# A change to a kernel

A Trainium2 kernel in raw Bass. Each change is traced through the code before it is run; then its result is given, and at the end why.

## The inputs

From the reference program:

~~~python
kernel_name = 'mk_pixart_seq_d1_seqx_r2_338e10'
~~~

The reference program's inputs, by name, type and shape:

~~~text
x: float32 [1, 4096, 512]
ctx_1024: float32 [1, 3202, 512]
cond_1024: float32 [1, 512]
L0_xcond_Wq: float32 [512, 512]
L0_xcond_bq: float32 [512]
L0_xcond_Wkv: float32 [512, 1024]
L0_xcond_bkv: float32 [1024]
L0_xcond_Wp: float32 [512, 512]
L0_xcond_bp: float32 [512]
L0_xcond_Wss_q: float32 [512, 1024]
L0_xcond_bss_q: float32 [1024]
L0_xcond_Wss_kv: float32 [512, 1024]
L0_xcond_bss_kv: float32 [1024]
~~~

## The kernel

This version passes the check below. Parts that the changes do not touch are left out, as marked.

~~~python
from contextlib import ExitStack
import concourse.bass as bass
# ... lines 3 to 9 stand in the diff
AX_X = mybir.AxisListType.X
RMAX = bass.bass_isa.ReduceOp.max
ds = bass.ds
EPS = 1e-5
NH = 16
SHIFT_OK_SUM = 1e25
SHIFT_OK_RECIP = 1e20
def cross_attention(nc, x, ctx, cond, Wq, bq, Wkv, bkv, Wp, bp, Wss_q, bss_q, Wss_kv, bss_kv, out):
    _, LQ, H = x.shape
    LKV = ctx.shape[1]
    DH = H // NH
    FT = H // P
    HG = P // DH
    NG = NH // HG
    QB = 512
    NB = LQ // QB
    TPB = QB // P
    NT = LKV // P
    TAIL = LKV - NT * P
    CT = 5
    NC = NT // CT
    KB = -(-LKV // QB)
    KP = KB * QB
    RING = 3
    PR = 5
    ADDS = NT - 1
    LAST = NG - 1
# ... lines 37 to 48 stand in the diff
    o_dram = nc.dram_tensor("o_sums", [H, LQ], F32).ap()
    l_dram = nc.dram_tensor("l_sums", [NH, LQ], F32).ap()
    r_dram = nc.dram_tensor("l_recip", [NH, LQ], F32).ap()
    START = 64
# ... lines 53 to 61 left out
    def prologue():
        with ExitStack() as st:
            def sb(name, shape, dt=F32):
                return st.enter_context(nc.sbuf_tensor(name, shape, dt))
            def sem(name):
                return st.enter_context(nc.semaphore(name))
            ident = sb("ident", [P, P])
# ... lines 69 to 81 left out
            bq_c = sb("bq_c", [P, FT])
            bk_c = sb("bk_c", [P, FT])
            bv0_b = sb("bv0_b", [P, TPB, P])
            bp_b = sb("bp_b", [P, H])
# ... lines 86 to 93 stand in the diff
            aggr = sb("aggr", [P, TPB, 2])
# ... lines 95 to 97 left out
            bank = st.enter_context(nc.psum_tensor("bank", [P, 8, 512], F32))
            consts = sem("consts")
# ... lines 100 to 107 left out
            ss_cols = sem("ss_cols")
# ... lines 109 to 115 stand in the diff
            sp_carrier = sem("sp_carrier_p")
            stat_step = sem("stat_step")
            h_ready = sem("h_ready")
# ... lines 119 to 139 stand in the diff
                    return (self.n - NB) * QB if self.kv else self.n * QB
            N_ALL = NB + KB
# ... lines 142 to 157 left out
            with nc.Block() as block:
                @block.sync
                def _(sp):
# ... lines 161 to 167 left out
                    for w, weight in enumerate((Wss_q, Wss_kv)):
# ... lines 169 to 171 left out
                        if w == 0:
                            sp.dma_start(bp_b[:, :], bp.rearrange("(a n) -> a n", a=1)
                                         .broadcast_to([P, H])).then_inc(bp_in, 16)
                        first_load(w)
                    for b in blocks(sp):
                        cols = ds(b.token0(), QB)
                        if b.kv:
# ... lines 179 to 196 stand in the diff
                @block.gpsimd
                def _(pool):
                    raise_to_start(pool, from_start)
                    nc.gpsimd.memset(ident[:, :], 0.0).then_inc(consts, 1)
# ... lines 201 to 229 left out
                def _(pe):
# ... lines 231 to 258 left out
                    for b in blocks(pe):
                        if ahead(b, 1):
                            transposes(ahead(b, 1))
# ... lines 262 to 274 stand in the diff
                                                      start=(k == 0), stop=(k == FT - 1))
                            mm.then_inc(proj_done, 1)
                            for j in range(TPB):
                                for k in range(FT):
                                    mm = nc.tensor.matmul(bank[:, 5 + 2 * b.par, j * P:(j + 1) * P],
# ... lines 280 to 283 left out
                def _(act):
# ... lines 285 to 317 left out
                    for b in blocks(act):
                        if ahead(b, 1):
# ... lines 320 to 332 stand in the diff
                    nc.vector.tensor_scalar_add(silu_d[:, :], silu_e[:, :], 1.0).then_inc(silu_step, 1)
# ... lines 334 to 381 left out
                    nc.vector.tensor_scalar_add(mod[:, :, 0:FT], cols[:, :, 0:FT], 1.0)
                    nc.vector.tensor_copy(mod[:, :, FT:2 * FT], cols[:, :, FT:2 * FT]).then_inc(mod_ready, 1)
                    scale(Blk(0, 1, False))
                    for b in blocks(dve):
# ... lines 386 to 397 stand in the diff
                            nc.vector.tensor_tensor(vs[:, :, :].rearrange("p j f -> p (j f)"), bank[:, 5 + 2 * b.par, :],
                                                    bv0_b[:, :, :].rearrange("p j f -> p (j f)"),
                                                    ALU.add).then_inc(v_ready, 1)
    def attention_and_check():
        with ExitStack() as st:
            def sb(name, shape, dt=F32):
# ... lines 404 to 414 stand in the diff
            acc2 = sb("acc2", [P, HG, QB])
            o_sb = sb("o_sb", [P, QB])
            l_sb = sb("l_sb", [P, QB])
            ones = sb("ones", [P, DH])
            ones_blk = sb("ones_blk", [TAIL * HG, P])
            zero_bias = sb("zero_bias", [P, 1])
            s_max = sb("s_max", [P, 1])
# ... lines 422 to 427 left out
            W5 = H * 4
            work = sb("work", [P, 5 * W5])
            xt = work[:, 0:W5].rearrange("p (t q) -> p t q", t=FT)
            wk = work[:, W5:W5 + H].rearrange("p (t n) -> p t n", t=FT)
# ... lines 432 to 448 stand in the diff
            ring = st.enter_context(nc.psum_tensor("ring", [P, 2 * RING, 512], F32))
            o_ps = st.enter_context(nc.psum_tensor("o_ps", [P, 512], F32))
            l_ps = st.enter_context(nc.psum_tensor("l_ps", [P, 512], F32))
            consts = sem("consts_a")
            fills = sem("fills")
            exact_consts = sem("exact_consts")
            k_in = [sem(f"k_in{c}") for c in range(NC)]
            tail_in = sem("tail_in")
            q_in = [sem(f"q_in{i}") for i in range(2)]
# ... lines 458 to 470 stand in the diff
            m_rows = sem("m_rows")
# ... lines 472 to 489 left out
            l_taken = sem("l_taken")
            group_max = sem("group_max")
            rows_taken = sem("rows_taken")
# ... lines 493 to 499 stand in the diff
            on_ready = sem("on_ready")
# ... lines 501 to 507 stand in the diff
            AT_Y = (0, 9, 14, 19)
            AT_SAMPLE = 18
            class Unit:
                def __init__(self, G, half, par):
                    self.G, self.par = G, par
                    self.b = 2 * half + par
                    self.u = G * NB + self.b
                    self.use = G * (NB // 2) + half
                    self.starts_group = isinstance(half, int) and half == 0 and par == 0
# ... lines 517 to 520 left out
            def scores_done(U, n):
# ... lines 522 to 550 stand in the diff
                sp.wait_ge(o_taken, START + U.u + 1)
                sp.dma_start(o_dram[ds(g * P, P), ds(U.b * QB, QB)], o_sb[:, :]).then_inc(o_out, 16)
            def store_l(sp, g, U):
                sp.wait_ge(l_taken, START + U.u + 1)
# ... lines 555 to 565 left out
            class Task:
                def __init__(self, g, b):
                    self.g, self.b = g, b
                    self.t = g * KB + b
            def load_xt(sp, T):
                sp.wait_ge(kv_ready, START + 2 * T.t)
                sp.sem_inc(sp_carrier, 1)
                sp.dma_start(xt, xt_dram[:, ds(T.b * QB, QB)].rearrange("(t p) q -> p t q", p=P)).then_inc(xt_in, 16)
# ... lines 574 to 582 stand in the diff
                sp.wait_ge(v_done, START + T.t + 1)
                sp.dma_start(v_dram[cols, rows].rearrange("(j p) f -> p j f", p=P), v_st).then_inc(v_out, 16)
            def load_xy(sp, b, half):
                sp.wait_ge(y_out[half], START + 16 * b)
# ... lines 587 to 613 left out
            def transfers(sp):
                load_q(sp, 0, Unit(0, 0, 0))
                load_keys(sp, 0, 0, [0])
                for g in groups(sp):
# ... lines 618 to 628 left out
                    def unit(U, prev, nxt):
                        load_q(sp, g, nxt)
                        load_xt(sp, Task(g, U.b))
                        store_o(sp, g, prev)
                        store_v(sp, Task(g, prev.b))
                        store_l(sp, g, prev)
                        store_k(sp, Task(g, U.b))
                    with sp.Fori(1, NB // 2) as half:
                        unit(Unit(g, half - 1, 1), Unit(g, half - 1, 0), Unit(g, half, 0))
                        unit(Unit(g, half, 0), Unit(g, half - 1, 1), Unit(g, half, 1))
                    load_q(sp, g + 1, Unit(g + 1, 0, 0))
# ... lines 640 to 646 stand in the diff
                load_tail(sp, LAST, LAST)
# ... lines 648 to 709 left out
            def sample_maxima(pool):
                with pool.Fori(0, NG) as G:
                    pool.wait_ge(sample_max, G + 1)
# ... lines 713 to 749 stand in the diff
                    if t == 0:
                        pe.wait_ge(o_taken, START + U.u)
                    for h in range(HG):
                        cols = slice(h * DH, (h + 1) * DH)
# ... lines 754 to 760 left out
                def denominators(U, steps=(0, 1)):
                    for step in steps:
# ... lines 763 to 768 left out
                        else:
                            nc.tensor.matmul(l_ps[:, :], ones_blk[:, :], pt_tail[U.par][:, :], start=False, stop=True,
# ... lines 771 to 795 stand in the diff
                        pe.wait_ge(task_w_in, TASK_W * (T.g + 1))
                        pe.wait_ge(xt_in, 16 * (T.t + 1))
                        pe.wait_ge(l_taken, START + T.g * NB + T.b)
                    if half in (0, 1):
                        cols = slice(half * QB // 2, (half + 1) * QB // 2)
                        mm = nc.tensor.matmul(l_ps[:, cols], wk[:, k, :], xt[:, k, cols],
                                              start=(k == 0), stop=(k == FT - 1))
# ... lines 803 to 809 stand in the diff
                            mm = nc.tensor.matmul(l_ps[:, j * P:(j + 1) * P], xt[:, k, j * P:(j + 1) * P], wv[:, k, :],
                                                  start=(k == 0), stop=(k == FT - 1))
                            if i == FT * TPB - 1:
                                mm.then_inc(kv_ready, 1)
                def output_step(b, j, g, bank):
                    if g == 0:
                        if b == 0 and j == 0:
                            pe.wait_ge(wp_in, 16)
                        pe.wait_ge(on_ready, START + b + 1)
                    divided = o_in if b == NB - 1 else on
                    mm = nc.tensor.matmul(bank, divided[:, g, j * P:(j + 1) * P], wp[:, g, :],
                                          start=(g == 0), stop=(g == NG - 1))
# ... lines 822 to 852 stand in the diff
                    with pe.Fori(0, NG) as g:
                        with pe.Fori(0, NB // 2) as half:
# ... lines 855 to 868 stand in the diff
                            denominators(Unit(g - 1, NB // 2 - 1, 1), [t - AT_L])
                        project(Task(g, 0), t)
# ... lines 871 to 878 left out
                    def last_side(t):
                        if t == AT_L:
# ... lines 881 to 888 stand in the diff
                        unit(U[1], U[2], side_of(U[1], U[0]))
                        unit(U[2], U[3], side_of(U[2], U[1]))
                    unit(Unit(g, NB // 2 - 1, 1), Unit(g + 1, 0, 0), last_side)
# ... lines 892 to 917 left out
            def act_run(act, exact):
# ... lines 919 to 927 left out
                def unit(U, side):
                    for t in range(NT):
                        act.wait_ge(pv_done, START + NT * U.u + t - PR + 1)
                        if t < PR:
                            act.wait_ge(p_added, START + ADDS * (U.u - 1) + add_of(t + NT - PR))
                        else:
                            act.wait_ge(p_added, START + ADDS * U.u + add_of(t - PR))
                        for pair in range(2):
                            n = 2 * t + pair
                            act.wait_ge(s_ready, scores_done(U, n))
                            bank = 2 * (n % RING)
                            nc.scalar.activation(pt[t % PR][:, 2 * pair:2 * pair + 2, :], ring[:, bank:bank + 2, :],
                                                 ACT.Exp, scale=SCALE, bias=bias[:, :]).then_inc(e_done, 1)
                        side(t)
                    act.wait_ge(s_ready, scores_done(U, ITEMS - 1))
                    rows = TAIL * HG
                    nc.scalar.activation(pt_tail[U.par][:, :], ring[0:rows, 2 * ((ITEMS - 1) % RING), :],
                                         ACT.Exp, scale=SCALE, bias=bias[0:rows, :]).then_inc(e_done, 1)
                def new_shift(G):
                    if not (isinstance(G, int) and G == 0):
                        act.wait_ge(e_done, G * NB * ITEMS)
# ... lines 949 to 958 stand in the diff
                            for par in range(2):
                                U = Unit(g + NG, half, par)
                                unit(U, lambda t: None)
# ... lines 962 to 964 left out
                def side_of(prev, T, at_l=AT_L + 3):
                    def side(t):
                        if prev is not None and t == 0:
                            take_o(prev)
# ... lines 969 to 975 stand in the diff
                    before = None if isinstance(g, int) else Unit(g - 1, NB // 2 - 1, 1)
                    unit(Unit(g, 0, 0), side_of(before, Task(g, 0)))
# ... lines 978 to 989 left out
            def dve_run(dve, exact):
                def unit(U, side):
                    sums = (acc[U.par], acc2)
                    for t in [1] + list(range(3, NT)):
                        k = add_of(t)
                        dve.wait_ge(e_done, scores_done(U, 2 * t + 1))
                        if k == 1:
                            dve.wait_ge(l_ready, START + U.u - 1)
                        elif k == 2:
                            dve.wait_ge(p_added, START + ADDS * U.u)
                        else:
                            dve.wait_ge(p_added, START + ADDS * U.u + k - 2)
                        a = sums[(k - 1) % 2]
                        nc.vector.tensor_tensor(a[:, :, :], (pt[t - 1] if k <= 2 else a)[:, :, :], pt[t % PR][:, :, :],
                                                ALU.add).then_inc(p_added, 1)
                        side(t)
# ... lines 1006 to 1019 stand in the diff
                    nc.vector.tensor_tensor(v_st, l_ps[:, :].rearrange("p (j n) -> p j n", j=TPB), bv_b,
                                            ALU.add).then_inc(v_done, 1)
# ... lines 1022 to 1042 left out
                def row_maxima(v):
                    for hs in range(HG * TPB):
                        for part in range(3):
                            dve.wait_ge(rows_ready, 3 * (HG * TPB * v + hs) + part + 1)
                            src = o_ps[:, 0:P + TAIL] if part == 2 else \
                                ring[:, 3 * part:3 * part + 3, :].rearrange("p b n -> p (b n)")
                            nc.vector.reduce_max(m_part[:, hs, part:part + 1], src, AX_X).then_inc(rows_taken, 1)
                    dve.wait_ge(rows_taken, START + 3 * HG * TPB * (v + 1))
# ... lines 1051 to 1057 stand in the diff
                            for par in range(2):
                                U = Unit(g + NG, half, par)
# ... lines 1060 to 1082 stand in the diff
                            for j, at in enumerate(AT_Y):
                                if t == at + NG - 1:
                                    add_y(b - 2, j, l_ps[:, :])
# ... lines 1086 to 1116 left out
            with nc.Block() as block:
# ... lines 1118 to 1124 left out
                        store_reciprocals(sp)
# ... lines 1126 to 1132 stand in the diff
                    pool.wait_ge(consts, 3)
                    nc.gpsimd.affine_select(out=blk, in_=blk, compare_op=ALU.is_ge, fill=0.0, base=0,
                                            pattern=[[-TAIL, HG], [0, DH]], channel_multiplier=1).then_inc(consts, 1)
                    pool.wait_ge(consts, 4)
                    nc.gpsimd.affine_select(out=blk, in_=blk, compare_op=ALU.is_ge, fill=0.0, base=TAIL - 1,
# ... lines 1138 to 1149 stand in the diff
                @block.tensor
                def _(pe):
                    pe.wait_ge(consts, 5)
# ... lines 1153 to 1175 left out
    def exact_epilogue():
        with ExitStack() as st:
            def sb(name, shape, dt=F32):
                return st.enter_context(nc.sbuf_tensor(name, shape, dt))
            def sem(name):
                return st.enter_context(nc.semaphore(name))
# ... lines 1182 to 1288 left out
~~~

## The check

Each version is built for the chip and then run in the instruction-level simulator with its race detector on. The run must end, and the outputs must be finite and agree with the reference within bounds. A version can fail by a data race, a semaphore race, a deadlock, NaN or inf, wrong values, a read of memory that it has not written, or a refusal by the build. The simulator fills memory that was never written with NaN and refuses most reads of bytes that still belong to an earlier tile.

## Change 1, to the kernel above

~~~diff
--- before.py
+++ after.py
@@ -3,7 +3,6 @@
 from concourse import mybir
 P = 128
 F32 = mybir.dt.float32
-F32R = mybir.dt.float32r
 I32 = mybir.dt.int32
 ALU = mybir.AluOpType
 ACT = mybir.ActivationFunctionType
@@ -37,12 +36,11 @@
     ITEMS = 2 * NT + 1
     UNITS = NG * NB
     SCALE = float(DH) ** -0.5
-    SEL = P + TAIL
     assert DH == 32 and HG == 4 and TAIL * HG <= 32 and ITEMS % RING == 0 and NT % PR == 0 and NT % CT == 0
     assert LKV - (KB - 1) * QB == P + TAIL and NB % 2 == 0 and KB == NB - 1
     x2, ctx2, out2 = x[0], ctx[0], out[0]
-    q_dram = nc.dram_tensor("q_split", [2, H, LQ], F32).ap()
-    k_dram = nc.dram_tensor("k_split", [2, H, KP], F32).ap()
+    q_dram = nc.dram_tensor("q_full", [H, LQ], F32).ap()
+    k_dram = nc.dram_tensor("k_full", [H, KP], F32).ap()
     v_dram = nc.dram_tensor("v_full", [KP, H], F32).ap()
     xt_dram = nc.dram_tensor("ctx_t", [H, KP], F32).ap()
     xb_dram = nc.dram_tensor("x_bias", [LQ, H], F32).ap()
@@ -86,8 +84,7 @@
             xin = [sb(f"xin{i}", [P, TPB, H]) for i in range(2)]
             hn = [sb(f"hn{i}", [P, TPB, H]) for i in range(2)]
             xt = [sb(f"xt{i}", [P, FT, QB]) for i in range(2)]
-            hi = [sb(f"hi{i}", [P, FT, QB], F32R) for i in range(2)]
-            lo = [sb(f"lo{i}", [P, FT, QB], F32R) for i in range(2)]
+            qk = [sb(f"qk{i}", [P, FT, QB]) for i in range(2)]
             vs = sb("vs", [P, TPB, P])
             xb = sb("xb", [P, TPB, H])
             stats = sb("stats", [P, TPB, 6])
@@ -109,7 +106,6 @@
             mod_ready = sem("mod_ready")
             first_in = [sem(f"first_in{i}") for i in range(2)]
             x_in = [sem(f"x_in{i}") for i in range(2)]
-            hi_ready = sem("hi_ready")
             rstd_ready = sem("rstd_ready")
             xb_ready = sem("xb_ready")
             wait_carrier = sem("wait_carrier")
@@ -119,21 +115,21 @@
             t_ready = sem("t_ready")
             xt_ready = sem("xt_ready")
             proj_done = sem("proj_done")
-            lo_ready = sem("lo_ready")
+            qk_ready = sem("qk_ready")
             v_ready = sem("v_ready")
             xb_out = sem("xb_out")
             xt_out = [sem(f"xt_out{i}") for i in range(2)]
-            split_out = [sem(f"split_out{i}") for i in range(2)]
+            qk_out = [sem(f"qk_out{i}") for i in range(2)]
             v_out = sem("v_out")
-            from_start = [stat_step, h_ready, t_ready, xt_ready, proj_done, lo_ready, v_ready, v_out, xb_out]
-            from_start += split_out + xt_out
+            from_start = [stat_step, h_ready, t_ready, xt_ready, proj_done, qk_ready, v_ready, v_out, xb_out]
+            from_start += qk_out + xt_out
             class Blk:
                 def __init__(self, half, off, kv, last=False):
                     self.half, self.off, self.kv, self.last = half, off, kv, last
                     self.n = 2 * half + off
                     self.par = off % 2
                     self.use = half + off // 2
-                    self.splits = NB * FT + (self.n - NB) if kv else self.n * FT
+                    self.stored = NB * FT + (self.n - NB) if kv else self.n * FT
                     self.results = NB * FT + 2 * (self.n - NB) if kv else self.n * FT
                     self.m_tiles = 1 if kv else FT
                 def token0(self):
@@ -179,18 +175,17 @@
                             sp.wait_ge(xt_ready, START + FT * (b.n + 1))
                             sp.dma_start(xt_dram[:, cols].rearrange("(t p) q -> p t q", p=P),
                                          xt[b.par][:, :, :]).then_inc(xt_out[b.par], 16)
-                        dst = (k_dram if b.kv else q_dram)[:, 0:b.m_tiles * P, :]
-                        sp.wait_ge(lo_ready, START + b.splits + b.m_tiles)
+                        dst = (k_dram if b.kv else q_dram)[0:b.m_tiles * P, :]
+                        sp.wait_ge(qk_ready, START + b.stored + b.m_tiles)
                         sp.sem_inc(sp_carrier, 1)
-                        for part, tile in ((0, hi), (1, lo)):
-                            sp.dma_start(dst[part, :, cols].rearrange("(t p) q -> p t q", p=P),
-                                         tile[b.par][:, 0:b.m_tiles, :].bitcast(F32)).then_inc(split_out[b.par], 16)
+                        sp.dma_start(dst[:, cols].rearrange("(t p) q -> p t q", p=P),
+                                     qk[b.par][:, 0:b.m_tiles, :]).then_inc(qk_out[b.par], 16)
                         if b.kv:
                             sp.wait_ge(v_ready, START + b.n - NB + 1)
                             sp.dma_start(v_dram[cols, 0:P].rearrange("(j p) f -> p j f", p=P),
                                          vs[:, :, :]).then_inc(v_out, 16)
                     for par in range(2):
-                        sp.wait_ge(split_out[par], START + 32 * ((N_ALL + 1 - par) // 2))
+                        sp.wait_ge(qk_out[par], START + 16 * ((N_ALL + 1 - par) // 2))
                         sp.wait_ge(xt_out[par], START + 16 * ((KB + 1 - par) // 2))
                     sp.wait_ge(v_out, START + 16 * KB)
                     sp.wait_ge(xb_out, START + 16 * NB)
@@ -262,13 +257,13 @@
                         pe.wait_ge(xt_ready, START + FT * (b.n + 1))
                         if not b.kv:
                             for m in range(FT):
-                                pe.wait_ge(lo_ready, START + FT * (b.n - 1) + m + 1)
+                                pe.wait_ge(qk_ready, START + FT * (b.n - 1) + m + 1)
                                 for k in range(FT):
                                     mm = nc.tensor.matmul(bank[:, 4 + m, :], wq[:, k, m * P:(m + 1) * P],
                                                           xt[b.par][:, k, :], start=(k == 0), stop=(k == FT - 1))
                                 mm.then_inc(proj_done, 1)
                         else:
-                            pe.wait_ge(lo_ready, START + b.splits - 1)
+                            pe.wait_ge(qk_ready, START + b.stored - 1)
                             pe.wait_ge(v_ready, START + b.n - NB - 1)
                             for k in range(FT):
                                 mm = nc.tensor.matmul(bank[:, 4 + 2 * b.par, :], wk0[:, k, :], xt[b.par][:, k, :],
@@ -320,13 +315,6 @@
                             modulate(ahead(b, 1))
                             if not ahead(b, 1).kv:
                                 store_residual(ahead(b, 1))
-                        bias = bk_c if b.kv else bq_c
-                        act.wait_ge(split_out[b.par], START + 32 * b.use)
-                        for m in range(b.m_tiles):
-                            act.wait_ge(proj_done, START + b.results + m + 1)
-                            src = bank[:, 4 + (2 * b.par if b.kv else m), :]
-                            nc.scalar.activation(hi[b.par][:, m, :], src, ACT.Identity,
-                                                 bias=bias[:, m:m + 1]).then_inc(hi_ready, 1)
                 @block.vector
                 def _(dve):
                     dve.wait_ge(silu_step, 1)
@@ -386,12 +374,12 @@
                         if ahead(b, 2):
                             normalise(ahead(b, 2))
                         bias = bk_c if b.kv else bq_c
+                        dve.wait_ge(qk_out[b.par], START + 16 * b.use)
                         for m in range(b.m_tiles):
-                            dve.wait_ge(hi_ready, b.splits + m + 1)
+                            dve.wait_ge(proj_done, START + b.results + m + 1)
                             src = bank[:, 4 + (2 * b.par if b.kv else m), :]
-                            nc.vector.scalar_tensor_tensor(out=lo[b.par][:, m, :], in0=src, scalar=bias[:, m:m + 1],
-                                                           in1=hi[b.par][:, m, :].bitcast(F32),
-                                                           op0=ALU.add, op1=ALU.subtract).then_inc(lo_ready, 1)
+                            nc.vector.tensor_scalar(qk[b.par][:, m, :], src, bias[:, m:m + 1], None,
+                                                    ALU.add).then_inc(qk_ready, 1)
                         if b.kv:
                             dve.wait_ge(v_out, START + 16 * (b.n - NB))
                             dve.wait_ge(proj_done, START + b.results + 2)
@@ -404,11 +392,11 @@
                 return st.enter_context(nc.sbuf_tensor(name, shape, dt))
             def sem(name):
                 return st.enter_context(nc.semaphore(name))
-            ks = sb("ks", [P, HG, NT * P], F32R)
-            kt = sb("kt", [P, HG * SEL], F32R)
+            ks = sb("ks", [P, NT * P])
+            kt = sb("kt", [P, HG * TAIL])
             vg = sb("vg", [P, NT, P])
             vt = sb("vt", [TAIL * HG, P])
-            qs = [sb(f"qs{i}", [P, HG, QB], F32R) for i in range(2)]
+            qs = [sb(f"qs{i}", [P, QB]) for i in range(2)]
             pt = [sb(f"pt{i}", [P, HG, QB]) for i in range(PR)]
             pt_tail = [sb(f"pt_tail{i}", [TAIL * HG, QB]) for i in range(2)]
             acc = [sb(f"acc{i}", [P, HG, QB]) for i in range(2)]
@@ -432,17 +420,16 @@
             wv = work[:, W5 + H:W5 + 2 * H].rearrange("p (t n) -> p t n", t=FT)
             bk_c = work[:, 2 * W5 - 1:2 * W5]
             bv_b = work[:, W5 + 2 * H:W5 + 3 * H].rearrange("p (j n) -> p j n", j=TPB)
-            k_hi = work[:, 2 * W5:2 * W5 + H]
-            k_lo = work[:, 2 * W5 + H:2 * W5 + 2 * H]
+            k_st = work[:, 2 * W5:2 * W5 + H]
             v_st = work[:, 2 * W5 + 2 * H:2 * W5 + 3 * H].rearrange("p (j n) -> p j n", j=TPB)
             def quarter(i):
                 return work[:, i * W5:(i + 1) * W5].rearrange("p (g q) -> p g q", g=NG)
             wp, o_in, r_b, on, xy = (quarter(i) for i in range(5))
             l_all = sb("l_all", [P, NH * LQ // P])[:, :]
             r_all = sb("r_all", [P, NH * LQ // P])[:, :]
-            m_row = work[0:1, 0:W5].rearrange("p (h q) -> p h q", h=HG)
-            row_tail = work[0:1, W5:W5 + HG * SEL]
-            row1 = work[0:1, 2 * W5:2 * W5 + P]
+            m_row = work[:, 0:QB]
+            row_tail = work[:, W5:W5 + HG * TAIL]
+            row1 = work[:, 2 * W5:2 * W5 + P]
             ident = work[:, 3 * W5:3 * W5 + P]
             m_part = work[:, 4 * W5:4 * W5 + 3 * HG * TPB].rearrange("p (c k) -> p c k", k=3)
             m_col = work[:, 4 * W5 + H:4 * W5 + H + HG * TPB]
@@ -458,13 +445,13 @@
             s_ready = sem("s_ready")
             e_done = sem("e_done")
             sample_ready = sem("sample_ready")
+            sample_part = sem("sample_part")
             sample_max = sem("sample_max")
             wait_carrier = sem("wait_carrier_a")
             sp_carrier = sem("sp_carrier")
             shift_ready = sem("shift_ready")
             task_w_in = sem("task_w_in")
             xt_in = sem("xt_in")
-            hi_done = sem("hi_done")
             rows_ready = sem("rows_ready")
             m_ready = sem("m_ready")
             m_turned = sem("m_turned")
@@ -493,7 +480,7 @@
             o_out = sem("o_out")
             l_out = sem("l_out")
             kv_ready = sem("kv_ready")
-            lo_done = sem("lo_done")
+            k_done = sem("k_done")
             v_done = sem("v_done")
             k_out = sem("k_out")
             v_out = sem("v_out_a")
@@ -501,7 +488,7 @@
             y_added = sem("y_added")
             y_out = [sem(f"y_out{i}") for i in range(2)]
             from_start = [pv_done, p_added, o_ready, o_taken, l_ready, l_taken, group_max, rows_taken, o_out, l_out,
-                          kv_ready, lo_done, v_done, k_out, v_out, on_ready, y_added] + y_out
+                          kv_ready, k_done, v_done, k_out, v_out, on_ready, y_added] + y_out
             AT_L = 4
             AT_K = 7
             V_STEPS = (18, 18, 18, 19, 19, 19, 20, 20, 21, 21, 22, 22, 23, 23, 24, 24)
@@ -522,29 +509,23 @@
                 return U.u * ITEMS + n + 1
             def add_of(t):
                 return max(t - 1, 1) if t < 2 or t > 3 else 2
-            def tail_of(t, h):
-                return t[:, h * P:(h + 1) * P]
+            def rows_of(h):
+                return slice(h * DH, (h + 1) * DH)
             def load_q(sp, g, U):
                 sp.wait_ge(o_ready, START + U.u - 1)
-                for r in range(4):
-                    src = q_dram[r % 2, ds(g * P, P), ds(U.b * QB, QB)].rearrange("(h d) q -> d h q", d=DH)
-                    sp.dma_start(qs[U.par][r * DH:(r + 1) * DH, :, :].bitcast(F32), src).then_inc(q_in[U.par], 16)
+                sp.dma_start(qs[U.par][:, :], q_dram[ds(g * P, P), ds(U.b * QB, QB)]).then_inc(q_in[U.par], 16)
             def load_keys(sp, g, G, parts=range(NC)):
                 for c in parts:
                     sp.wait_ge(pv_done, START + (G * NB - 1) * NT + CT * (c + 1))
                     keys = slice(c * CT * P, (c + 1) * CT * P)
-                    for r in range(4):
-                        src = k_dram[r // 2, ds(g * P, P), keys].rearrange("(h d) k -> d h k", d=DH)
-                        sp.dma_start(ks[r * DH:(r + 1) * DH, :, keys].bitcast(F32), src).then_inc(k_in[c], 16)
+                    sp.dma_start(ks[:, keys], k_dram[ds(g * P, P), keys]).then_inc(k_in[c], 16)
                     sp.dma_start(vg[:, c * CT:(c + 1) * CT, :],
                                  v_dram[keys, ds(g * P, P)].rearrange("(t p) n -> p t n", p=P)).then_inc(k_in[c], 16)
             def load_tail(sp, g, G):
                 sp.wait_ge(o_ready, START + G * NB)
-                for r in range(4):
-                    src = k_dram[r // 2, ds(g * P, P), NT * P:LKV].rearrange("(h d) k -> d h k", d=DH)
-                    dst = kt[r * DH:(r + 1) * DH, :].rearrange("p (h c) -> p h c", c=SEL)[:, :, 0:TAIL]
-                    sp.dma_start(dst.bitcast(F32), src).then_inc(tail_in, 16)
                 for h in range(HG):
+                    sp.dma_start(kt[rows_of(h), h * TAIL:(h + 1) * TAIL],
+                                 k_dram[ds(g * P + h * DH, DH), NT * P:LKV]).then_inc(tail_in, 16)
                     sp.dma_start(vt[TAIL * h:TAIL * (h + 1), h * DH:(h + 1) * DH],
                                  v_dram[NT * P:LKV, ds(g * P + h * DH, DH)]).then_inc(tail_in, 16)
             def store_o(sp, g, U):
@@ -574,9 +555,8 @@
             def store_k(sp, T):
                 cols = ds(T.b * QB, QB)
                 rows = ds((T.g + 1) * P, P)
-                sp.wait_ge(lo_done, START + T.t + 1)
-                sp.dma_start(k_dram[0, rows, cols], k_hi).then_inc(k_out, 16)
-                sp.dma_start(k_dram[1, rows, cols], k_lo).then_inc(k_out, 16)
+                sp.wait_ge(k_done, START + T.t + 1)
+                sp.dma_start(k_dram[rows, cols], k_st).then_inc(k_out, 16)
             def store_v(sp, T):
                 cols = ds(T.b * QB, QB)
                 rows = ds((T.g + 1) * P, P)
@@ -640,7 +620,7 @@
                     store_o(sp, g, Unit(g, NB // 2 - 1, 0))
                     store_v(sp, Task(g, KB - 1))
                     store_l(sp, g, Unit(g, NB // 2 - 1, 0))
-                    sp.wait_ge(k_out, START + 32 * KB * (g + 1))
+                    sp.wait_ge(k_out, START + 16 * KB * (g + 1))
                     sp.wait_ge(v_out, START + 16 * KB * (g + 1))
                     load_keys(sp, g + 1, g + 1)
                 U = [Unit(LAST, b // 2, b % 2) for b in range(NB)]
@@ -713,37 +693,38 @@
                     pool.sem_inc(wait_carrier, 1)
                     nc.gpsimd.partition_all_reduce(g_max[:, :], s_max[:, :], P, RMAX).then_inc(group_max, 1)
             def pe_run(pe, exact):
-                def scores(U, n, first):
-                    bank = 2 * (n % RING)
-                    if n >= RING:
-                        pe.wait_ge(e_done, scores_done(U, n - RING))
-                    elif not first:
-                        pe.wait_ge(e_done, U.u * ITEMS + n - RING + 1)
-                        if n == 0 and U.starts_group:
-                            pe.wait_ge(k_in[0], 80 * (U.G + 1))
-                    if n == 0:
-                        pe.wait_ge(q_in[U.par], 64 * (U.use + 1))
-                    if n == ITEMS - 1:
-                        if U.starts_group and not exact:
-                            pe.wait_ge(tail_in, 128 * (U.G + 1))
+                def scores(U, t, first=False):
+                    if not first:
+                        pe.wait_ge(e_done, U.u * ITEMS + 2 * t - 1)
+                    if t == 0:
+                        pe.wait_ge(q_in[U.par], 16 * (U.use + 1))
+                    if U.starts_group and not exact and t % CT == 0:
+                        pe.wait_ge(k_in[t // CT], 32 * (U.G + 1))
+                    for h in range(HG):
+                        n, i = divmod(2 * t * 2 + h, 2)
+                        rows = rows_of(h)
+                        mm = nc.tensor.matmul(ring[:, 2 * (n % RING) + i, :], ks[rows, t * P:(t + 1) * P],
+                                              qs[U.par][rows, :], start=True, stop=not exact)
+                        if i == 1 and not exact:
+                            mm.then_inc(s_ready, 1)
+                    if exact:
                         for h in range(HG):
-                            mm = nc.tensor.matmul(ring[:, bank, :], tail_of(kt, h), qs[U.par][:, h, :],
-                                                  start=(h == 0), stop=(h == HG - 1 and not exact))
-                        if exact:
-                            for h in range(HG):
-                                mm = nc.tensor.matmul(ring[:, bank, :], tail_of(row_tail, h), m_row[0:1, h, :],
-                                                      start=False, stop=(h == HG - 1))
-                    else:
-                        t, pair = divmod(n, 2)
-                        if U.starts_group and not exact and pair == 0 and t % CT == 0 and t > 0:
-                            pe.wait_ge(k_in[t // CT], 80 * (U.G + 1))
-                        for i in range(2):
-                            h = 2 * pair + i
-                            mm = nc.tensor.matmul(ring[:, bank + i, :], ks[:, h, t * P:(t + 1) * P],
-                                                  qs[U.par][:, h, :], start=True, stop=not exact)
-                            if exact:
-                                mm = nc.tensor.matmul(ring[:, bank + i, :], row1[0:1, :], m_row[0:1, h, :],
-                                                      start=False, stop=True)
+                            n, i = divmod(2 * t * 2 + h, 2)
+                            rows = rows_of(h)
+                            mm = nc.tensor.matmul(ring[:, 2 * (n % RING) + i, :], row1[rows, :], m_row[rows, :],
+                                                  start=False, stop=True)
+                            if i == 1:
+                                mm.then_inc(s_ready, 1)
+                def tail_scores(U):
+                    bank = 2 * ((ITEMS - 1) % RING)
+                    pe.wait_ge(e_done, U.u * ITEMS + ITEMS - RING)
+                    if U.starts_group and not exact:
+                        pe.wait_ge(tail_in, 128 * (U.G + 1))
+                    mm = nc.tensor.matmul(ring[0:HG * TAIL, bank, :], kt[:, :], qs[U.par][:, :],
+                                          start=True, stop=not exact)
+                    if exact:
+                        mm = nc.tensor.matmul(ring[0:HG * TAIL, bank, :], row_tail[:, :], m_row[:, :],
+                                              start=False, stop=True)
                     mm.then_inc(s_ready, 1)
                 def weigh(U, t):
                     pe.wait_ge(e_done, scores_done(U, 2 * t + 1))
@@ -771,25 +752,34 @@
                                              skip_group_check=True).then_inc(l_ready, 1)
                 def unit(U, nxt, side):
                     for t in range(NT):
-                        for n in (2 * t + RING, 2 * t + RING + 1):
-                            if n < ITEMS:
-                                scores(U, n, exact)
-                            elif nxt is not None:
-                                scores(nxt, n - ITEMS, False)
+                        if t < NT - 1:
+                            scores(U, t + 1)
+                        else:
+                            tail_scores(U)
                         weigh(U, t)
                         if t == NT - 1:
+                            if nxt is not None:
+                                scores(nxt, 0)
                             weigh_tail(U)
                         side(t)
-                    if nxt is not None:
-                        scores(nxt, RING - 1, False)
-                def sample(G):
-                    pe.wait_ge(q_in[0], 64 * (Unit(G, 0, 0).use + 1))
-                    pe.wait_ge(k_in[0], 80 * (G + 1))
-                    pe.wait_ge(l_taken, START + Unit(G, 0, 0).u - 1)
+                def first_sample():
+                    pe.wait_ge(q_in[0], 16)
+                    pe.wait_ge(k_in[0], 32)
                     for h in range(HG):
-                        mm = nc.tensor.matmul(l_ps[:, h * P:(h + 1) * P], ks[:, h, 0:P], qs[0][:, h, 0:P],
+                        mm = nc.tensor.matmul(ring[:, h, 0:P], ks[rows_of(h), 0:P], qs[0][rows_of(h), 0:P],
                                               start=True, stop=True)
                     mm.then_inc(sample_ready, 1)
+                    pe.wait_ge(sample_max, 1)
+                def sample(G, h):
+                    if h == 0:
+                        pe.wait_ge(q_in[0], 16 * (Unit(G, 0, 0).use + 1))
+                        pe.wait_ge(k_in[0], 32 * (G + 1))
+                        pe.wait_ge(l_taken, START + Unit(G, 0, 0).u - 1)
+                    else:
+                        pe.wait_ge(sample_part, (HG - 1) * (G - 1) + h)
+                    mm = nc.tensor.matmul(l_ps[:, h * P:(h + 1) * P], ks[rows_of(h), 0:P], qs[0][rows_of(h), 0:P],
+                                          start=True, stop=True)
+                    mm.then_inc(sample_ready if h == HG - 1 else sample_part, 1)
                 def project(T, t):
                     half, k = divmod(t - AT_K, FT)
                     if t == AT_K:
@@ -803,7 +793,7 @@
                         if k == FT - 1 and half == 1:
                             mm.then_inc(kv_ready, 1)
                     if t == V_STEPS[0]:
-                        pe.wait_ge(lo_done, START + T.t + 1)
+                        pe.wait_ge(k_done, START + T.t + 1)
                     for i, at in enumerate(V_STEPS):
                         if at == t:
                             j, k = divmod(i, FT)
@@ -822,31 +812,32 @@
                     if g == NG - 1:
                         mm.then_inc(y_done, 1)
                 def row_maxima(U, v):
-                    pe.wait_ge(q_in[U.par], 64 * (U.use + 1))
+                    pe.wait_ge(q_in[U.par], 16 * (U.use + 1))
                     for c in range(NC):
-                        pe.wait_ge(k_in[c], 80 * (U.G + 1))
+                        pe.wait_ge(k_in[c], 32 * (U.G + 1))
                     pe.wait_ge(tail_in, 128 * (U.G + 1))
                     pe.wait_ge(o_taken, START + U.u)
-                    pe.wait_ge(exact_consts, 4 + HG)
+                    pe.wait_ge(exact_consts, 5 + 2 * HG)
                     chunks = [slice(c * 512, min((c + 1) * 512, NT * P)) for c in range((NT * P + 511) // 512)]
                     for hs in range(HG * TPB):
                         h, sub = divmod(hs, TPB)
-                        q = qs[U.par][:, h, sub * P:(sub + 1) * P]
+                        rows = rows_of(h)
+                        q = qs[U.par][rows, sub * P:(sub + 1) * P]
                         for part in range(3):
                             pe.wait_ge(rows_taken, START + 3 * (HG * TPB * v + hs) + part - 2)
                             if part < 2:
                                 for c in range(3 * part, 3 * part + 3):
-                                    mm = nc.tensor.matmul(ring[:, c, :], q, ks[:, h, chunks[c]], start=True, stop=True)
+                                    mm = nc.tensor.matmul(ring[:, c, :], q, ks[rows, chunks[c]], start=True, stop=True)
                             else:
-                                nc.tensor.matmul(o_ps[:, 0:P], q, ks[:, h, chunks[6]], start=True, stop=True)
-                                mm = nc.tensor.matmul(o_ps[:, P:P + TAIL], q, kt[:, h * SEL:h * SEL + TAIL],
+                                nc.tensor.matmul(o_ps[:, 0:P], q, ks[rows, chunks[6]], start=True, stop=True)
+                                mm = nc.tensor.matmul(o_ps[:, P:P + TAIL], q, kt[rows, h * TAIL:(h + 1) * TAIL],
                                                       start=True, stop=True)
                             mm.then_inc(rows_ready, 1)
                     pe.wait_ge(m_ready, v + 1)
                     for hs in range(HG * TPB):
                         h, sub = divmod(hs, TPB)
-                        mm = nc.tensor.matmul(ring[0:1, h, sub * P:(sub + 1) * P], m_col[:, hs:hs + 1], ident[:, :],
-                                              start=True, stop=True)
+                        mm = nc.tensor.matmul(ring[h * DH:h * DH + 1, 0, sub * P:(sub + 1) * P], m_col[:, hs:hs + 1],
+                                              ident[:, :], start=True, stop=True)
                     mm.then_inc(m_turned, 1)
                     pe.wait_ge(m_rows, v + 1)
                 if exact:
@@ -855,14 +846,12 @@
                             for par in range(2):
                                 U = Unit(g + NG, half, par)
                                 row_maxima(U, g * NB + U.b)
-                                for n in range(RING):
-                                    scores(U, n, True)
+                                scores(U, 0, True)
                                 unit(U, None, lambda t: None)
                                 denominators(U)
                     return
-                sample(0)
-                for n in range(RING):
-                    scores(Unit(0, 0, 0), n, True)
+                first_sample()
+                scores(Unit(0, 0, 0), 0, True)
                 for g in groups(pe):
                     def first_side(t):
                         if 0 <= t - AT_L < 2 and not isinstance(g, int):
@@ -881,8 +870,8 @@
                             pe.wait_ge(v_done, START + KB * (g + 1))
                         if 0 <= t - AT_L < 2:
                             denominators(Unit(g, NB // 2 - 1, 0), [t - AT_L])
-                        if t == AT_SAMPLE:
-                            sample(g + 1)
+                        if 0 <= t - AT_SAMPLE < HG:
+                            sample(g + 1, t - AT_SAMPLE)
                     unit(Unit(g, 0, 0), Unit(g, 0, 1), first_side)
                     with pe.Fori(1, NB // 2) as half:
                         U = [Unit(g, half - 1, 0), Unit(g, half - 1, 1), Unit(g, half, 0), Unit(g, half, 1)]
@@ -949,10 +938,10 @@
                     act.wait_ge(group_max, START + G + 1)
                     nc.scalar.activation(shift[:, :], g_max[:, :], ACT.Copy, scale=-SCALE).then_inc(shift_ready, 1)
                     act.wait_ge(shift_ready, G + 1)
-                def split_hi(T):
+                def take_k(T):
                     act.wait_ge(kv_ready, START + 2 * T.t + 1)
-                    act.wait_ge(k_out, START + 32 * T.t)
-                    nc.scalar.activation(k_hi.bitcast(F32R), l_ps[:, :], ACT.Identity, bias=bk_c).then_inc(hi_done, 1)
+                    act.wait_ge(k_out, START + 16 * T.t)
+                    nc.scalar.activation(k_st, l_ps[:, :], ACT.Identity, bias=bk_c).then_inc(k_done, 1)
                 if exact:
                     with act.Fori(0, NG) as g:
                         with act.Fori(0, NB // 2) as half:
@@ -969,7 +958,7 @@
                         if prev is not None and t == at_l:
                             take_l(prev)
                         if T is not None and t == AT_K + 2 * FT + 1:
-                            split_hi(T)
+                            take_k(T)
                     return side
                 new_shift(0)
                 for g in groups(act):
@@ -1006,14 +995,14 @@
                     dve.wait_ge(p_added, START + ADDS * U.u + ADDS - 1)
                     nc.vector.tensor_tensor(sums[0][:, :, :], sums[0][:, :, :], acc2[:, :, :],
                                             ALU.add).then_inc(p_added, 1)
+                def first_sample():
+                    dve.wait_ge(sample_ready, 1)
+                    nc.vector.tensor_reduce(s_max[:, :], ring[:, 0:HG, 0:P], op=ALU.max, axis=mybir.AxisListType.XY
+                                            ).then_inc(sample_max, 1)
                 def take_sample(G):
                     dve.wait_ge(sample_ready, G + 1)
                     dve.wait_ge(group_max, START + G)
                     nc.vector.reduce_max(s_max[:, :], l_ps[:, :], AX_X).then_inc(sample_max, 1)
-                def split_lo(T):
-                    dve.wait_ge(hi_done, T.t + 1)
-                    nc.vector.scalar_tensor_tensor(out=k_lo.bitcast(F32R), in0=l_ps[:, :], scalar=bk_c, in1=k_hi,
-                                                   op0=ALU.add, op1=ALU.subtract).then_inc(lo_done, 1)
                 def take_v(T):
                     dve.wait_ge(kv_ready, START + 2 * T.t + 2)
                     dve.wait_ge(v_out, START + 16 * T.t)
@@ -1051,7 +1040,9 @@
                     nc.vector.tensor_reduce(m_col[:, :], m_part[:, :, :], op=ALU.max, axis=AX_X,
                                             negate=True).then_inc(m_ready, 1)
                     dve.wait_ge(m_turned, v + 1)
-                    nc.vector.tensor_copy(m_row[0:1, :, :], ring[0:1, 0:HG, :]).then_inc(m_rows, 1)
+                    for h in range(HG):
+                        i = nc.vector.tensor_copy(m_row[h * DH:h * DH + 1, :], ring[h * DH:h * DH + 1, 0, :])
+                    i.then_inc(m_rows, 1)
                 if exact:
                     with dve.Fori(0, NG) as g:
                         with dve.Fori(0, NB // 2) as half:
@@ -1060,23 +1051,21 @@
                                 row_maxima(g * NB + U.b)
                                 unit(U, lambda t: None)
                     return
-                take_sample(0)
+                first_sample()
                 for g in groups(dve):
-                    def task_side(T, before):
+                    def task_side(last, before):
                         def side(t):
                             if before is not None and t == 1:
                                 take_v(before)
-                            if T is not None and t == AT_K + 2 * FT + 1:
-                                split_lo(T)
-                            if T is None and t == AT_SAMPLE + 1:
+                            if last and t == AT_SAMPLE + HG:
                                 take_sample(g + 1)
                         return side
-                    unit(Unit(g, 0, 0), task_side(Task(g, 0), None))
+                    unit(Unit(g, 0, 0), task_side(False, None))
                     with dve.Fori(1, NB // 2) as half:
                         U = [Unit(g, half - 1, 0), Unit(g, half - 1, 1), Unit(g, half, 0)]
                         for before, now in ((U[0], U[1]), (U[1], U[2])):
-                            unit(now, task_side(Task(g, now.b), Task(g, before.b)))
-                    unit(Unit(g, NB // 2 - 1, 1), task_side(None, Task(g, KB - 1)))
+                            unit(now, task_side(False, Task(g, before.b)))
+                    unit(Unit(g, NB // 2 - 1, 1), task_side(True, Task(g, KB - 1)))
                 for b in range(NB):
                     def side(t):
                         if b >= 2:
@@ -1126,7 +1115,7 @@
                 @block.gpsimd
                 def _(pool):
                     raise_to_start(pool, from_start)
-                    nc.gpsimd.memset(kt[:, :].bitcast(F32), 0.0).then_inc(consts, 1)
+                    nc.gpsimd.memset(kt[:, :], 0.0).then_inc(consts, 1)
                     nc.gpsimd.memset(vt[:, :], 0.0).then_inc(consts, 1)
                     nc.gpsimd.memset(ones_blk[:, :], 1.0).then_inc(consts, 1)
                     blk = ones_blk[:, :].rearrange("p (h d) -> p h d", h=HG)
@@ -1138,12 +1127,15 @@
                                             pattern=[[TAIL, HG], [0, DH]], channel_multiplier=-1).then_inc(consts, 1)
                     sample_maxima(pool)
                     with again(pool):
-                        nc.gpsimd.memset(row1, 1.0).then_inc(exact_consts, 1)
+                        nc.gpsimd.memset(row1, 0.0).then_inc(exact_consts, 1)
                         nc.gpsimd.memset(row_tail, 0.0).then_inc(exact_consts, 1)
+                        nc.gpsimd.memset(m_row, 0.0).then_inc(exact_consts, 1)
                         nc.gpsimd.memset(ident, 0.0).then_inc(exact_consts, 1)
-                        pool.wait_ge(exact_consts, 3)
+                        pool.wait_ge(exact_consts, 4)
                         for h in range(HG):
-                            nc.gpsimd.memset(row_tail[:, h * SEL:h * SEL + TAIL], 1.0).then_inc(exact_consts, 1)
+                            nc.gpsimd.memset(row1[h * DH:h * DH + 1, :], 1.0).then_inc(exact_consts, 1)
+                            nc.gpsimd.memset(row_tail[h * DH:h * DH + 1, h * TAIL:(h + 1) * TAIL], 1.0
+                                             ).then_inc(exact_consts, 1)
                         nc.gpsimd.affine_select(out=ident, in_=ident, compare_op=ALU.not_equal, fill=1.0,
                                                 base=0, pattern=[[-1, P]], channel_multiplier=1
                                                 ).then_inc(exact_consts, 1)
~~~

### Trace

1. Hunks in order.
- `F32R` and `SEL` go; `q_dram`, `k_dram` become single planes.
- Prologue: `hi`/`lo` become `qk`; `hi_ready` goes; `lo_ready`, `split_out` become `qk_ready`, `qk_out`; one store per block; DVE adds the bias straight from `bank`.
- Attention tiles: `ks` [P, NT*P], `kt` [P, HG*TAIL], `qs` [P, QB], `k_st`; `m_row`, `row_tail`, `row1` span all partitions; `sample_part` is new; `k_done` replaces `lo_done`.
- `load_q`, `load_keys`, `store_k`: fewer DMAs, new counts; `load_tail` keeps its 4 + 4 DMAs.
- PE: `scores` per tile t with four row tiles, `tail_scores`, new `unit` order, `first_sample` in `ring`, `sample(G, h)` in `l_ps`, `row_maxima` in row tiles.
- ACT `take_k`; DVE `first_sample`, `m_row` copies, `take_sample` at `AT_SAMPLE + HG`; Pool memsets with more `exact_consts`.

2. Numbers. `W5 = H*4` split by FT and QB = 512 gives H = 512, FT = 4, NG = 4. `V_STEPS` ends at 24 and `chunks[6]` is P wide, so NT = 25, ITEMS = 51, NC = 5. The assert `TAIL * HG <= 32` gives TAIL ≤ 8.

3. Prologue. Do the counts follow the halved DMAs? One store adds 16; the final wait is `16 * ((N_ALL + 1 - par) // 2)`. DVE overwrites `qk[par]` after `dve.wait_ge(qk_out[b.par], START + 16 * b.use)` and reads the bank after `proj_done`. PE rewrites bank 4+m after `qk_ready >= START + FT*(b.n-1) + m + 1`, the read of that bank by the previous block. First kv block (par 0) writes banks 4 and 5 after `b.stored - 1` = NB*FT − 1 reads, which covers m = 0, 1, 2 of the last q block. The next kv block writes 6, 7 after NB*FT reads. The removed ACT block took only its `split_out` and `proj_done` waits, both now on DVE.

4. DMA counts. `q_in`: 16 per use. `k_in[c]`: `ks` plus `vg` = 32. `tail_in`: 4 + 4 DMAs = 128, the constant left in place. `k_out`: 16 per task. All agree with the new waits. `kt` is block diagonal over a memset of zero, and PE waits `consts >= 5`.

5. Ring banks. Tile t writes pairs n = 2t, 2t+1 into banks 2(n%3)+i; t = 0 gives 0..3, t = 1 gives 4, 5, 0, 1. Each row tile has its own bank within a call. The wait `e_done >= U.u*ITEMS + 2t - 1` covers items 0..2t−2; pair 2t+1 reuses the slot of item 2t−2, so it suffices. t = 24: wait 47 covers item 46, slot of pair 49. For `nxt` at t = 0: the wait covers items up to 49 of the previous unit; pairs 0, 1 reuse the slots of 48, 49. The tail (bank 4) waits 48, item 47. Tile 1 of the next unit takes bank 4 after `e_done >= u*51 + 1`, which includes the tail exp. A bank passing from one row tile to another is ordered through `s_ready` and `e_done`.

6. Can the new order stall? `scores(t+1)` needs item 2t, whose own waits are for `s_ready` of tile t, `pv_done` of t−5 and `p_added` of t−5, all earlier. `s_ready` rises 2 per tile plus 1 for the tail, in item order, 51 per unit. `k_in[c]` at t = 5c is raised by loads gated on the previous group's `pv_done`. No cycle appears.

7. `ks` reload. Chunk c waits `pv_done` of tile 5c+4 of the group's last unit; those scores precede that weigh and are ordered by `e_done`. `sample(g+1, ·)` at t = 18..21 reads chunk 0 after `k_in[0] >= 32*(G+1)`.

8. `sample(G, h)`. Four row tiles write one bank, `l_ps`. The Trainium skill, "PSUM — Partial Sum Buffer", states that different row tiles may not write one bank at once and need software synchronisation. Here h ≥ 1 waits `sample_part >= 3(G-1) + h`: G = 1 gives 1, 2, 3, G = 3 gives 7, 8, 9, each the completion of h−1. For h = 0, `l_taken >= START + u - 1` follows the denominators. After h = 3, DVE reads at t = 22 under `sample_ready >= G+1`. The next PE write of `l_ps` is the denominators at t = 4 of the next unit (t = 5 in the last group), behind `p_added` counts from later DVE adds; those wait lines are left out. `first_sample` uses banks 0..3, one per row tile, and `pe.wait_ge(sample_max, 1)` holds `scores` until DVE has read them.

9. Does dropping `split_lo` leave `l_ps` unguarded? `take_k` reads after `kv_ready` and increments `k_done`; the V projection waits `k_done >= START + T.t + 1`; `store_k` waits the same; `k_st` is rewritten after `k_out >= START + 16*T.t`. The chain is whole.

10. Exact path. `exact_consts`: 4 memsets + 2·4 + 1 = 13 = `5 + 2 * HG`. `work` slices stay disjoint: 0..512, 2048..2056, 4096..4224. `row_maxima` moves between row tiles at hs = 4, 8, 12: banks 0..2 wait `rows_taken >= 3hs − 2`, part 0 of hs−1; part 1 waits 3hs − 1; `o_ps` waits 3hs. The `m_col` matmuls use 128 rows and column tiles at partitions 0, 32, 64, 96 of bank 0; their `start=True` clears bits only and none accumulates. The correction matmul for head h uses the same rows and bank as its score matmul, opened with `start=True`, and no other start hits that bank between them. `row1` has ones only on row h·32, so −max is added once; `row_tail` does the same for tail rows. Whether this path runs depends on `again`, which is left out.

11. Row-tile neighbours. `weigh` writes `o_ps` with 128 rows and starts after `e_done`; the tail matmul follows `weigh(23)` into bank 4, apart from the banks 0..3 of tile 24. `scores(nxt, 0)` in banks 0..3 follows. Operands start at partitions 0, 32, 64, 96 for both `ks[rows]` and `qs[rows]`, positions that the Trainium skill, "TensorE: Matmul & The Clock Gate", lists as legal. `s_ready` rides on h = 1 and h = 3, and the same page states that matmuls, tiled ones included, complete in program order, so h = 0 and h = 2 are covered. The DVE `tensor_reduce` over `ring[:, 0:HG, 0:P]` has one PSUM input.

12. Values. Plain fp32 q·k over 32 rows replaces the four-term split; the tail rows h·TAIL.. line up with `vt`. Unwritten PSUM rows are not read: ACT takes `ring[0:rows]` for the tail.

13. No count, bank or first read fails. The riskiest new access is the four row tiles of `sample(G, h)` writing the single bank `l_ps`, closed by `pe.wait_ge(sample_part, (HG - 1) * (G - 1) + h)`; next is ring reuse, closed by `U.u * ITEMS + 2 * t - 1`. The forecast is a pass.

Verdict before the run: it passes the check (chance of passing: 66 in 100).

### Result

The version passed the check.

## Why change 1 passed

A near version failed with a data race:

~~~text
PsumBankConflict: PSUM bank conflict (core 0): PE WRITE(l_ps) and the earlier PE WRITE(l_ps) both use PSUM bank 7, partitions 0-31, and nothing orders them: the earlier instruction is PE instruction #2318 and engine PE is only synchronized with PE instructions through #2313. PSUM collision: two Tensor Engine matmuls from different row tiles (stationary operands at SBUF partitions 0 and 32, tiling mode 32x128) write the same PSUM bank quadrant (partitions 0-127 and 0-127) without ordering. The PE array runs different row tiles of one tiling mode concurrently; on trn2 this is NRT error 1004 (PSUM_COLLISION) at 4 or more fp32 columns per matmul and silently wrong sums at 1-2 columns.
[cut]
~~~

From that version to this one (the hunks that bear on the fault; 3 others are left out):

~~~diff
--- before.py
+++ after.py
@@ -446,4 +446,5 @@
             e_done = sem("e_done")
             sample_ready = sem("sample_ready")
+            sample_part = sem("sample_part")
             sample_max = sem("sample_max")
             wait_carrier = sem("wait_carrier_a")
@@ -775,8 +776,9 @@
                         pe.wait_ge(k_in[0], 32 * (G + 1))
                         pe.wait_ge(l_taken, START + Unit(G, 0, 0).u - 1)
+                    else:
+                        pe.wait_ge(sample_part, (HG - 1) * (G - 1) + h)
                     mm = nc.tensor.matmul(l_ps[:, h * P:(h + 1) * P], ks[rows_of(h), 0:P], qs[0][rows_of(h), 0:P],
                                           start=True, stop=True)
-                    if h == HG - 1:
-                        mm.then_inc(sample_ready, 1)
+                    mm.then_inc(sample_ready if h == HG - 1 else sample_part, 1)
                 def project(T, t):
                     half, k = divmod(t - AT_K, FT)
~~~

The weakest place is `sample(G, h)`. The change turns its four matmuls into row tiles: `ks[rows_of(h), 0:P]` starts at SBUF partitions 0, 32, 64, 96, and all four write columns of the one bank `l_ps`. In the kernel before the change these matmuls used the full 128 rows of `ks[:, h, 0:P]`, so no two row tiles shared the bank.

The rule stands in the Trainium skill, "PSUM — Partial Sum Buffer": different row tiles may not write one bank at once, and software must order them. The message agrees and names two PE writes to `l_ps` with stationary operands at partitions 0 and 32, which fits h = 0 and h = 1 of `sample`. In the near version only h = 3 of the four incremented anything, and no PE wait between h = 0 and h = 1 covered h = 0.

The passing version adds `pe.wait_ge(sample_part, (HG - 1) * (G - 1) + h)` and an increment of `sample_part` on h = 0, 1, 2. For G = 1 the waits are 1, 2, 3, for G = 3 they are 7, 8, 9, each the completion of head h − 1. `scores` and `first_sample` need no such wait among their heads, since each head has its own bank of `ring`. The version was not run on a chip.

The trace in hindsight. Step 8 decided it: it found the four row tiles in `l_ps` and the `sample_part` wait that orders them, the same line whose absence broke the near version. One ground was false, in step 2. Step 8 rested on left-out lines for the denominators' write of `l_ps` after `take_sample`; the clean run settles that for the simulator. Step 10 left open whether the exact path runs, since `again` is left out; the result does not settle this. The values of step 2 are right, but its ground for H is not: `W5 = H * 4` equals FT * QB for every H, so that split fixes nothing. H = 512 follows from `NH = 16` and the assert `DH == 32`, and the recount of NT = 25 agrees.

To carry over. When a change narrows matmuls to 32-row slices at different start partitions, list the PSUM bank each one writes; where two row tiles of one tiling mode share a bank quadrant, even at disjoint columns, look for a semaphore wait that covers the earlier matmul's completion, or an explicit drain.
